# A change to a kernel

A Trainium2 kernel in Tile. Each change is traced through the code before it is run; then its result is given, and at the end why.

## The inputs

From the reference program:

~~~python
kernel_name = 'mk_sandwich_d2_jaxref_r4_1eff1b'
~~~

The reference program's inputs, by name, type and shape:

~~~text
L0_attn_x: float32 [8, 1024, 256]
L0_attn_Wq1: float32 [256, 256]
L0_attn_Wq2: float32 [256, 256]
L0_attn_Wk1: float32 [256, 256]
L0_attn_Wk2: float32 [256, 256]
L0_attn_Wv: float32 [256, 512]
L0_attn_Wo: float32 [512, 256]
L0_attn_lq1: float32 [16, 16]
L0_attn_lk1: float32 [16, 16]
L0_attn_lq2: float32 [16, 16]
L0_attn_lk2: float32 [16, 16]
L0_ffn_W1: float32 [1024, 256]
L0_ffn_b1: float32 [1024]
L0_ffn_W2: float32 [256, 1024]
L0_ffn_b2: float32 [256]
L1_attn_W1: float32 [256, 512]
L1_attn_b1: float32 [512]
L1_attn_W2: float32 [256, 256]
L1_attn_b2: float32 [256]
L1_attn_conv_shared_weight: float32 [16, 15]
L1_ffn_gate_w: float32 [16, 256]
L1_ffn_gate_b: float32 [16]
L1_ffn_We1: float32 [16, 256, 128]
L1_ffn_be1: float32 [16, 128]
L1_ffn_We2: float32 [16, 128, 256]
L1_ffn_be2: float32 [16, 256]
L1_ffn_We3: float32 [16, 256, 128]
L1_ffn_be3: float32 [16, 128]
L1_ffn_ws1: float32 [256, 256]
L1_ffn_bs1: float32 [256]
L1_ffn_ws2: float32 [256, 256]
L1_ffn_bs2: float32 [256]
L1_ffn_ws3: float32 [256, 256]
L1_ffn_bs3: float32 [256]
~~~

## The kernel

This version passes the check below. Parts that the changes do not touch are left out, as marked.

~~~python
import math
from contextlib import ExitStack
import concourse.bass as bass
import concourse.tile as tile
from concourse import mybir
from concourse.bass import ds
from concourse.masks import make_causal_mask, make_identity
from concourse._compat import with_exitstack
F32 = mybir.dt.float32
BF16 = mybir.dt.bfloat16
F32R = mybir.dt.float32r
I32 = mybir.dt.int32
U32 = mybir.dt.uint32
AF = mybir.ActivationFunctionType
ALU = mybir.AluOpType
AX = mybir.AxisListType
PSUM = bass.MemoryType.PSUM
P = 128
EPS = 1e-5
LAM_INIT = 0.8 - 0.6 * math.exp(-0.3 * 11)
NEG = -1e30
@with_exitstack
# ... lines 23 to 31 left out
):
    nc = tc.nc
    B, T, D = x.shape
    NB = T // P
    ND = D // P
    H, HD = lq1.shape
    VD = 2 * HD
    HC = P // VD
    NHC = H // HC
    FF = F1.shape[0]
    NF = FF // P
    TAPS = cw.shape[1]
    PAD = TAPS // 2
    E = gate_w.shape[0]
    NG = 4
    TG = 512
    GB = TG // P
    NGRP = T // TG
    const = ctx.enter_context(tc.tile_pool(name="const", bufs=1))
    small = ctx.enter_context(tc.tile_pool(name="small", bufs=3))
    dram = ctx.enter_context(tc.tile_pool(name="dram", bufs=1, space=bass.MemoryType.DRAM))
    x1 = dram.tile([B, T, D], F32, name="x1")
    f1d = dram.tile([P, ND, FF], F32, name="f1d")
    f2d = dram.tile([P, NF, D], F32, name="f2d")
    wall = dram.tile([E, P, 3 * D + 2], F32, name="wall")
    zd = dram.tile([B * T, D], F32, name="zd")
    xnd = [dram.tile([n * T, D], F32, name=f"xnd{k}") for k, n in enumerate((2, 2, 2, 1, 1))]
    yd = [
        dram.tile([(2 * n * NB + E - 1) * P, D], F32, name=f"yd{k}") for k, n in enumerate((2, 2, 2, 1, 1))
    ]
    ident = const.tile([P, P], F32, name="ident")
    make_identity(nc, ident)
    ident16 = const.tile([P, P], BF16, name="ident16")
    nc.vector.tensor_copy(ident16, ident)
    causal = const.tile([P, P], F32, name="causal")
    make_causal_mask(nc, causal, mask_val=NEG)
    ones = const.tile([P, P], F32, name="ones")
    nc.vector.memset(ones, 1.0)
    nhalf = const.tile([P, H], F32, name="nhalf")
    nc.vector.memset(nhalf, -0.5)
    NH = cw.shape[0]
    WB = 2 * P
    skew_rows = dram.tile([NH, P * WB], F32, name="skew")
# ... lines 75 to 78 left out
    def inv_std(var, n, tag):
        ve = small.tile([P, n], F32, tag=f"ve{tag}", name="ve")
        nc.gpsimd.tensor_scalar(ve, var, EPS, 1.0, ALU.add, ALU.mult)
        rstd = small.tile([P, n], F32, tag=f"rstd{tag}", name="rstd")
        nc.gpsimd.tensor_tensor(rstd, ve, nhalf[:, :n], ALU.pow)
        return rstd
    def ln_transposed(xb, n0, dst, c0, work, psum, xn_tag="xn", psum_tag="pt", xn_bufs=None):
        st = small.tile([P, GB, 6], F32, tag="lnst", name="lnst")
        mv = small.tile([P, GB, 2], F32, tag="lnmv", name="lnmv")
# ... lines 88 to 92 left out
        xn = work.tile([P, GB, D], F32, tag=xn_tag, name="xn", bufs=xn_bufs)
        for n in range(GB):
            nc.vector.tensor_scalar(
                xn[:, n, :], xb[:, n0 + n, :], mv[:, n, 0:1], rstd[:, n : n + 1],
                ALU.subtract, ALU.mult,
            )
        for dc in range(ND):
            pt = psum.tile([P, TG], F32, tag=psum_tag, name="pt")
# ... lines 101 to 108 left out
    def ln_halves(xb, n0, hi, lo, work, psum):
        st = small.tile([P, GB, 6], F32, tag="lnst", name="lnst")
        mv = small.tile([P, GB, 2], F32, tag="lnmv", name="lnmv")
# ... lines 112 to 116 left out
        xn = work.tile([P, GB, D], F32, tag="xn", name="xn")
# ... lines 118 to 122 left out
        for dc in range(ND):
            pt = psum.tile([P, TG], F32, tag="pt", name="pt")
            for n in range(GB):
                nc.tensor.transpose(
                    pt[:, n * P : (n + 1) * P], xn[:, n, dc * P : (dc + 1) * P], ident
                )
            nc.scalar.copy(hi[:, dc, :], pt)
            nc.vector.tensor_tensor(lo[:, dc, :], pt, hi[:, dc, :].bitcast(F32), ALU.subtract)
    def add_normed(y, xs, work, store=None):
        st = small.tile([P, 6], F32, tag="arst", name="arst")
        nc.vector.bn_stats(st, y)
        mv = small.tile([P, 2], F32, tag="armv", name="armv")
        nc.vector.bn_aggr(mv, st)
        rstd = inv_std(mv[:, 1:2], 1, "ar")
        yn = work.tile([P, D], F32, tag="yn", name="yn")
        nc.vector.tensor_scalar(yn, y, mv[:, 0:1], rstd, ALU.subtract, ALU.mult)
        nc.gpsimd.tensor_tensor(xs, xs, yn, ALU.add)
        if store is not None:
            nc.sync.dma_start(store, xs)
    nrow = NF + C1.shape[1] // P + 2 * E + 2 * (ws1.shape[1] // P)
    biasT = const.tile([P, nrow], F32, name="biasT")
    col = {}
    right = [ExitStack() for _ in range(3)]
    def on_right(k, name, bufs, **kw):
        return right[k].enter_context(tc.tile_pool(name=name, bufs=bufs, side="right", **kw))
# ... lines 148 to 153 left out
    with ExitStack() as L:
        wp = L.enter_context(tc.tile_pool(name="attn_w", bufs=1))
        p1 = L.enter_context(tc.tile_pool(name="attn_1", bufs=1))
        p2 = L.enter_context(tc.tile_pool(name="attn_2", bufs=2))
        p3 = L.enter_context(tc.tile_pool(name="attn_3", bufs=3))
        ps_s = L.enter_context(tc.tile_pool(name="ps_s", bufs=3, space=PSUM))
        ps_v = L.enter_context(tc.tile_pool(name="ps_v", bufs=1, space=PSUM))
        causal16 = wp.tile([P, GB, P], BF16, name="causal16")
        for n in range(GB):
            nc.vector.tensor_copy(causal16[:, n, :], causal)
        NQ = H // 2
        VC = VD - 1
        def pm_tile(name):
            return ps_m.tile([P, 512], F32, tag="pm", name=name)
        WQ = r1.tile([P, ND, NQ // 2, 2, 4, HD], F32, name="WQ")
        WK = r1.tile([P, ND, NQ // 2, 2, 4, HD], F32, name="WK")
        scale = 1.0 / math.sqrt(HD)
        for m, (wq, wk) in enumerate(((Wq1, Wk1), (Wq2, Wk2))):
            for w, dst, s in ((wq, WQ, scale), (wk, WK, 1.0)):
                stage = p2.tile([P, ND, D], F32, tag="e", bufs=4, name="stage")
# ... lines 174 to 183 left out
        WV = r1.tile([P, ND, H, VD], F32, name="WV")
        nc.scalar.dma_start(WV.rearrange("p c h v -> p c (h v)"), Wv.rearrange("(c p) e -> p c e", p=P))
        for dc in range(ND):
            vm = small.tile([P, H], F32, tag="hmu", name="vm")
            nc.vector.tensor_reduce(vm, WV[:, dc, :, :], AX.X, ALU.add)
            nc.vector.tensor_scalar_mul(vm, vm, 1.0 / VD)
            nc.vector.tensor_tensor(
                WV[:, dc, :, :], WV[:, dc, :, :],
                vm.unsqueeze(2).to_broadcast([P, H, VD]), ALU.subtract,
            )
        WO = q1.tile([P, NHC, D], F32, name="WO")
        nc.scalar.dma_start(WO, Wo.rearrange("(c p) e -> p c e", p=P))
        ones_r = const.tile([P, P], F32R, name="ones_r")
        nc.vector.tensor_copy(ones_r, ones)
        lam_e = []
        for n, (lq, lk) in enumerate(((lq1, lk1), (lq2, lk2))):
            a = q2.tile([P, H, HD], F32, tag="w2", name="lama")
            c = q2.tile([P, H, HD], F32, tag="w2", name="lamb")
            for t, src in ((a, lq), (c, lk)):
                nc.sync.dma_start(
                    t.rearrange("p h d -> p (h d)"),
                    src.rearrange("h d -> (h d)").partition_broadcast(P),
                )
            nc.vector.tensor_mul(a, a, c)
            s = p1.tile([P, H], F32, tag="lams", name="lams")
            nc.vector.tensor_reduce(s, a, AX.X, ALU.add)
            e = p1.tile([P, H], F32, tag=f"lame{n}", name="lame")
            nc.scalar.activation(e, s, AF.Exp)
            lam_e.append(e)
        nlam = const.tile([P, H], F32, name="nlam")
        nc.vector.tensor_sub(nlam, lam_e[1], lam_e[0])
        nc.vector.tensor_scalar_add(nlam, nlam, -LAM_INIT)
        def bias_columns():
            rows = q2.tile([nrow, P], F32, tag="w2", name="brows")
# ... lines 218 to 224 left out
            ):
                n = ap.shape[0]
                nc.sync.dma_start(rows[at : at + n, :], ap)
                col[name] = at
                at += n
            pt = pm_tile("pt")
            nc.tensor.transpose(pt[:, :nrow], rows, ident[:nrow, :nrow])
            nc.vector.tensor_copy(biasT, pt[:, :nrow])
        now, waiting, count = [0], [], [0]
        def lazily(fn, columns, first, due):
            count[0] += 1
            waiting.append((now[0] + due, count[0], now[0] + first, columns, fn))
        def catch_up(room):
            for item in sorted(waiting):
                due, _, first, columns, fn = item
                if first <= now[0] and (due <= now[0] or columns <= room):
                    waiting.remove(item)
                    room -= columns
                    fn()
        xnTs, Vs, Os, quads, maxima = {}, {}, {}, {}, {}
        def ln_group(b, g):
            xa = r2.tile([P, GB, D], F32, tag="xa", name="xa")
# ... lines 247 to 249 left out
            st = small.tile([P, GB, 6], F32, tag="lnst", name="lnst")
            mv = small.tile([P, GB, 2], F32, tag="lnmv", name="lnmv")
            rstd = []
            def stats(n):
                nc.vector.bn_stats(st[:, n, :], xa[:, n, :])
            def power():
                for n in range(GB):
                    nc.vector.bn_aggr(mv[:, n, :], st[:, n, :])
                rstd.append(inv_std(mv[:, :, 1], GB, "ln"))
            def normalize(n):
                nc.vector.tensor_scalar(
                    xa[:, n, :], xa[:, n, :], mv[:, n, 0:1], rstd[0][:, n : n + 1],
                    ALU.subtract, ALU.mult,
                )
# ... lines 264 to 269 left out
            xnT = r2.tile([P, ND, TG], F32, tag=f"xnT{g}", bufs=1, name="xnT")
# ... lines 271 to 279 left out
        def values(b, n):
            V = p2.tile([P, H, VD], F32, tag="V", bufs=15, name="V")
# ... lines 282 to 293 left out
        def queries_keys(b, a):
            for W, k, g in ((WK, "K", 0), (WQ, "Q", 0), (WQ, "Q", 1), (WK, "K", 1)):
                C = r1.tile([P, 2, TG], F32R, tag=f"{k}C{g}", name=f"{k}C")
                compact[b, a, k, g] = C
                w = TG // 2 if g == 0 and W is WQ else TG
                raw = r1.tile([P, TG], F32, tag="raw", name="raw")
                for t0 in range(0, TG, w):
                    tok = slice(t0, t0 + w)
                    pq = pm_tile("pq")
                    for dc in range(ND):
# ... lines 304 to 317 left out
        def spread_rows(b, c, k, g):
            src = compact[b, c // 2, k, g]
            dst = p3.tile([P, 2, TG], F32R, tag=f"{k}{g}", bufs=2 + (k == "QK"[1 - g]), name=k)
            quads.setdefault((b, c), {})[k, g] = dst
            for p in range(2):
                rows = slice(64 * (c % 2) + 32 * p, 64 * (c % 2) + 32 * p + 32)
                d = dst[:, p, :].bitcast(F32).rearrange("(r s) t -> r s t", s=4)
                for s in range(4):
                    half = s % 2 if k == "Q" else s // 2
                    nc.sync.dma_start(d[:, s, :], src[rows, half, :].bitcast(F32))
            yield
        def max_rows(b, c):
            nmx, low, high = maxima.pop((b, c))
            hl = p2.tile([P, 4, 2, NB], F32R, tag="hl", name="hl")
            nc.vector.tensor_tensor(nmx[:, :, 1:], nmx[:, :, 1:], low[:, :, 1:], ALU.min)
            nc.vector.tensor_tensor(
                nmx[:, :, GB + 1 :], nmx[:, :, GB + 1 :], high[:, :, 1:], ALU.min
            )
            nc.vector.tensor_copy(hl[:, :, 0, :], nmx)
            nc.vector.tensor_tensor(hl[:, :, 1, :], nmx, hl[:, :, 0, :].bitcast(F32), ALU.subtract)
            yield
            pt = pm_tile("pt")
            nc.tensor.transpose(
                pt[: 8 * NB, :P], hl.bitcast(F32).rearrange("p m s i -> p (m s i)"), ident
            )
            mt = p2.tile([8 * NB, P], F32, tag="mt", name="mt")
            nc.scalar.copy(mt, pt[: 8 * NB, :P])
            M = p2.tile([P, T], F32R, tag="M", name="M")
            for m in range(4):
                for s in range(2):
                    r0 = (2 * m + s) * NB
                    nc.sync.dma_start(
                        M[32 * m + s : 32 * m + s + 1, :].bitcast(F32), mt[r0 : r0 + NB, :]
                    )
            quads[b, c]["M"] = M
            yield
        def attn_out(b, g):
            O, done = Os.pop((b, g)), []
            def head_norm(n):
                o = O[:, n, :, :]
                sq = q2.tile([P, H, VD], F32, tag="w2", name="hsq")
                var = small.tile([P, H], F32, tag="hvar", name="hvar")
                rstd = []
                def squares():
                    nc.vector.tensor_reduce(o[:, :, VC], o[:, :, :VC], AX.X, ALU.add, negate=True)
                    lazily(lambda: nc.scalar.activation(sq, o, AF.Square), 0, 1, 1)
                    lazily(variance, 700, 2, 3)
                def variance():
                    nc.vector.tensor_reduce(var, sq, AX.X, ALU.add)
                    nc.vector.tensor_scalar_mul(var, var, 1.0 / VD)
                    rstd.append(inv_std(var, H, "h"))
                    lazily(scale, 700, 2, 2)
                def scale():
                    nc.vector.tensor_scalar_mul(rstd[0], rstd[0], 1.0 - LAM_INIT)
                    nc.vector.tensor_tensor(
                        o, o, rstd[0].unsqueeze(2).to_broadcast([P, H, VD]), ALU.mult
                    )
                    done.append(n)
                lazily(squares, 600, (0, 1, 3, 6)[n], (0, 3, 5, 10)[n])
            for n in range(GB):
                head_norm(n)
            yield
            for n in range(GB):
                pt = pm_tile("pt")
                assert n in done
                of = O[:, n, :, :].rearrange("p h v -> p (h v)")
                for c in range(NHC):
                    nc.tensor.transpose(
                        pt[:, c * P : (c + 1) * P], of[:, c * P : (c + 1) * P], ident
                    )
                mT = q3.tile([P, NHC, P], F32, tag="mT", name="mT")
                nc.scalar.copy(mT.rearrange("p c q -> p (c q)"), pt)
                merged[b, g * GB + n] = mT
                yield
        merged = {}
        def project(b, i):
            xr = q2.tile([P, D], F32, tag="xr", name="xr")
# ... lines 395 to 401 left out
            y = q2.tile([P, D], F32, tag="y", name="y")
            nc.scalar.copy(y, py[:, :D])
            mv = small.tile([P, 2], F32, tag="armv", name="armv")
            rstd = []
            def stats():
                st = small.tile([P, 6], F32, tag="arst", name="arst")
                nc.vector.bn_stats(st, y)
                nc.vector.bn_aggr(mv, st)
                rstd.append(inv_std(mv[:, 1:2], 1, "ar"))
                lazily(add, 400, 1, 3)
            def add():
                nc.vector.tensor_scalar(y, y, mv[:, 0:1], rstd[0], ALU.subtract, ALU.mult)
                nc.gpsimd.tensor_tensor(xr, xr, y, ALU.add)
                nc.sync.dma_start(x1[b, i * P : (i + 1) * P, :], xr)
            lazily(stats, 600, 1, 3)
            yield
        def ternary(W, dst, tag):
            rows, cols = W.shape[0] // P, W.shape[1] // P
            src = [(r, c) for r in range(rows) for c in range(0, cols, 2)]
            ab = small.tile([P, len(src)], F32, tag=f"tab{tag}", bufs=1, name="tern_ab")
            hs = small.tile([P, 1], F32, tag=f"ths{tag}", bufs=1, name="tern_hs")
            nhs = small.tile([P, 1], F32, tag=f"tnhs{tag}", bufs=1, name="tern_nhs")
            def load(n):
                r, c = src[n]
                w = r1.tile([P, 2 * P], F32, tag="tw", name="tern_w")
                nc.sync.dma_start(w, W[r * P : (r + 1) * P, c * P : (c + 2) * P])
                return w
# ... lines 429 to 437 left out
            s1 = small.tile([P, 1], F32, tag="tern_s", bufs=1, name="tern_s")
# ... lines 439 to 441 left out
            sc = small.tile([P, 1], F32, tag=f"tsc{tag}", bufs=1, name="tern_sc")
# ... lines 443 to 448 left out
            def signs(n):
                w = load(n)
                lo = r1.tile([P, 2 * P], F32, tag="tlo", name="tern_lo")
                wt = r1.tile([P, 2 * P], F32, tag="tt", name="tern_t")
                def compare():
                    nc.vector.tensor_scalar(lo, w, nhs, None, ALU.is_lt)
                    nc.vector.scalar_tensor_tensor(wt, w, hs, lo, ALU.is_gt, ALU.subtract)
                lazily(compare, 800, 1, 1)
                return wt
            wt = signs(0)
            yield
            for n, (r, c) in enumerate(src):
# ... lines 461 to 465 left out
                to = r1.tile([P, 2, P], F32, tag="tlo", name="tern_o")
# ... lines 467 to 471 left out
        def filters():
            fw = p1.tile([NH, TAPS], F32, name="fw")
            nc.sync.dma_start(fw, cw)
            fm = p1.tile([NH, 1], F32, name="fm")
            fs = p1.tile([NH, 1], F32, name="fs")
            fg = r1.tile([P, WB], F32, tag="tlo", name="fg")[:NH, :]
# ... lines 478 to 495 left out
        def expert_rows(e):
            for k, W in ((0, We1), (D, We3)):
                nc.sync.dma_start(
                    wall[e, :, k : k + D].rearrange("p (c i) -> p c i", c=ND),
                    W[e].rearrange("(c p) i -> p c i", p=P),
                )
            nc.sync.dma_start(wall[e, :, 2 * D : 3 * D], We2[e])
            for k, c in ((3 * D, "e1"), (3 * D + 1, "e3")):
                nc.sync.dma_start(wall[e, :, k : k + 1], biasT[:, col[c] + e : col[c] + e + 1])
            yield
        order = [(b, c) for b in range(B) for c in range(NQ)]
        units = [
# ... lines 508 to 514 left out
            [(7, 512, 384), (5, 512, 128)],
            [(i, i * P, P) for i in range(GB, NB)],
            [],
        ]
# ... lines 519 to 521 left out
        NS_ = len(blocks)
        assert len(units) == NS_ and NB == 2 * GB and TG == 512
        assert sorted(p for u in units for p in u) == sorted(
            (i, k0, w) for i in range(NB) for k0, w in [(i * P, P)] + [
                (k, min(512, i * P - k)) for k in range(0, i * P, 512)
            ]
# ... lines 528 to 531 left out
        LEAD = NS_ + 4
        def score_banks():
            return ps_s.tile([P, 2, 512], F32, tag="sc", name="sc")
        def max_scores(u, p):
            b, c = order[u // NS_]
            parts = units[u % NS_]
            quad = quads[b, c]
            if u % NS_ == 0 and p == 0:
                maxima[b, c] = tuple(
                    p2.tile([P, 4, n], F32, tag=f"nmx{k}", name="nmx")
                    for k, n in enumerate((NB, NB, NB - GB))
                )
            if not parts:
                return
            diag = parts[0][1] == parts[0][0] * P
            sc = score_banks()
            if diag:
                for r in range(2):
                    nc.tensor.matmul(
                        sc[:, r, :], ident16, causal16.rearrange("p n q -> p (n q)"),
                        start=True, stop=False,
                    )
            at_ = 0
            for i, k0, w in parts:
                for r in range(2):
                    rows = slice(64 * r, 64 * r + 64)
                    nc.tensor.matmul(
                        sc[:, r, at_ : at_ + w],
                        quad["Q", i // GB][rows, p, (i % GB) * P : (i % GB + 1) * P],
                        quad["K", k0 // TG][rows, p, k0 % TG : k0 % TG + w],
                        start=not diag, stop=(not diag or i == parts[-1][0]),
                    )
                at_ += w
            maps = slice(2 * p, 2 * p + 2)
            if diag:
                i = parts[0][0]
                nc.vector.tensor_reduce(
                    maxima[b, c][0][:, maps, i : i + GB],
                    sc.rearrange("p m (n q) -> p m n q", q=P), AX.X, ALU.max, negate=True,
                )
                return
            at_ = 0
            for i, k0, w in parts:
                k = 1 if k0 == 0 else 2
                nc.vector.tensor_reduce(
                    maxima[b, c][k][:, maps, i if k == 1 else i - GB],
                    sc[:, :, at_ : at_ + w], AX.X, ALU.max, negate=True,
                )
                at_ += w
        def step_parts(t):
            g, kbs = blocks[t % NS_]
            at_ = 0
            for kb in kbs:
                q0 = max(0, (kb - GB * g) * P)
                yield kb, at_, q0
                at_ += TG - q0
        def exponentials(t, p):
            b, c = order[t // NS_]
            g = blocks[t % NS_][0]
            quad = quads[b, c]
            sc = score_banks()
            cols = diag = 0
            for kb, at_, q0 in step_parts(t):
                w = TG - q0
                qs = slice(g * TG + q0, (g + 1) * TG)
                for r in range(2):
                    rows = slice(64 * r, 64 * r + 64)
                    nc.tensor.matmul(
                        sc[:, r, at_ : at_ + w],
                        quad["K", kb // GB][rows, p, (kb % GB) * P : (kb % GB + 1) * P],
                        quad["Q", g][rows, p, q0:],
                        start=True, stop=False,
                    )
                for r in range(2):
                    rows = slice(64 * p + 32 * r, 64 * p + 32 * r + 2)
                    nc.tensor.matmul(
                        sc[:, r, at_ : at_ + w], ones_r[rows, :], quad["M"][rows, qs],
                        start=False, stop=True,
                    )
                cols = at_ + w
                diag += kb >= GB * g
            e = p2.tile([P, 2, TG], F32, tag="e", bufs=4, name="e")
            nc.scalar.activation(e[:, :, :cols], sc[:, :, :cols], AF.Exp)
            for k in range(diag):
                sq = e[:, :, k * P : (k + 1) * P]
# ... lines 617 to 623 left out
        def products(t, es):
# ... lines 625 to 627 left out
            if kbs[0] == 0:
                accs[t // NS_, g] = ps_v.tile([P, TG], F32, tag="acc", name="acc")
            acc = accs[t // NS_, g]
            for kb, at_, q0 in step_parts(t):
                for r in range(4):
                    nc.tensor.matmul(
                        acc[32 * r : 32 * r + 32, q0:], Vs[b, kb][:, 2 * c + r // 2, :],
                        es[r // 2][:, r % 2, at_ : at_ + TG - q0],
                        start=(kb == 0), stop=(last and kb == kbs[-1]),
                    )
            if last:
                oT = p2.tile([P, TG], F32, tag="oT", bufs=1, name="oT")
                nc.scalar.copy(oT, acc)
                accs[t // NS_, g] = oT
        def combine(n, g):
            b, c = order[n]
            if c == 0:
                Os[b, g] = q2.tile([P, GB, H, VD], F32, tag=f"O{g}", name="O")
# ... lines 646 to 649 left out
            op = p2.tile([P, GB, 4, VD], F32, tag="op", bufs=2, name="op")
            nc.scalar.copy(op.rearrange("p n m v -> p (n m v)"), pt)
            def maps():
                r = p2.tile([P, GB, 4], F32, tag="r", name="r")
# ... lines 654 to 670 left out
        def at(n, s, it):
            plan.setdefault(n * NS_ + s, []).append(it)
        def spread(it, places):
            for n, s in places:
                at(n, s, it)
        def later(make, *args):
            def run():
                yield from make(*args)
            return run()
        NQT = len(order)
# ... lines 681 to 715 left out
        before = [None]
# ... lines 717 to 733 left out
        def outputs_left(t):
            while t <= max(plan) or waiting:
                step(t)
                yield
                t += 1
        free_at = total - 2 * NS_ + 2
        with tc.manual_schedule():
            bias_columns()
            for t in range(min(plan), total + 6):
                if t == free_at:
                    right[1].close()
                    f1 = on_right(2, "ffn_1", 1)
                    F1T = f1.tile([P, ND, FF], F32R, name="F1T")
                    F2T = f1.tile([P, NF, D], F32R, name="F2T")
# ... lines 748 to 752 left out
    xpool = ctx.enter_context(tc.tile_pool(name="x", bufs=1, reuse_waits="tile"))
    X = []
    for b in range(B):
        xb = xpool.tile([P, NB, D], F32, tag=f"x{b}", name=f"x{b}")
        X.append(xb)
    def load_x(b):
        half = NB // 2
        for h in range(2):
            nc.sync.dma_start(
                X[b][:, h * half : (h + 1) * half, :],
                x1[b, h * half * P : (h + 1) * half * P, :].rearrange("(n p) d -> p n d", p=P),
            )
    load_x(0)
    lw = ctx.enter_context(tc.tile_pool(name="late_w", bufs=1))
    FB2 = lw.tile([P, D], F32, name="FB2")
    nc.sync.dma_start(FB2, fb2.partition_broadcast(P))
    C1s = lw.tile([P, ND, 2 * D], F32, name="C1s")
    nc.sync.dma_start(C1s, C1.rearrange("(c p) e -> p c e", p=P))
    C2s = lw.tile([P, ND, D], F32, name="C2s")
    nc.sync.dma_start(C2s, C2.rearrange("(c p) e -> p c e", p=P))
    band = lw.tile([P, cw.shape[0], P], F32, name="band")
    nc.sync.dma_start(band, skewed)
    ones_r2 = lw.tile([2, P], F32R, name="ones_r2")
    nc.vector.tensor_copy(ones_r2, ones[:2, :])
    CB1r = lw.tile([2, 2 * D], F32R, name="CB1r")
    CB2r = lw.tile([2, D], F32R, name="CB2r")
    def conv_biases():
        for bias, r in ((cb1, CB1r), (cb2, CB2r)):
            n = bias.shape[0]
            raw = q2.tile([1, n], F32, tag="w2", name="cbraw")
            hi = q2.tile([1, n], F32R, tag="w2", name="cbhi")
            lo = q3.tile([1, n], F32R, tag="mT", name="cblo")
# ... lines 785 to 791 left out
    S1 = lw.tile([P, ND, ws1.shape[1]], F32, name="S1")
    S3 = lw.tile([P, ND, ws1.shape[1]], F32, name="S3")
    NS = ws2.shape[0] // P
    S2 = lw.tile([P, NS, D], F32, name="S2")
    EB2 = lw.tile([E + 1, D], F32, name="EB2")
    GBs = lw.tile([P, E], F32, name="GBs")
    gw = lw.tile([E, D], F32, name="gw")
    gwT = lw.tile([P, ND, E], F32, name="gwT")
    def load_experts():
        nc.gpsimd.dma_start(S1, ws1.rearrange("(c p) e -> p c e", p=P))
        nc.gpsimd.dma_start(S3, ws3.rearrange("(c p) e -> p c e", p=P))
        nc.gpsimd.dma_start(S2, ws2.rearrange("(c p) e -> p c e", p=P))
        nc.gpsimd.dma_start(EB2[:E, :], be2)
        nc.gpsimd.dma_start(EB2[E : E + 1, :], bs2.rearrange("(o d) -> o d", o=1))
        nc.gpsimd.dma_start(GBs, gate_b.partition_broadcast(P))
        nc.gpsimd.dma_start(gw, gate_w)
    with ExitStack() as L:
        ps_t = L.enter_context(tc.tile_pool(name="fps_t", bufs=1, space=PSUM))
        ps_h = L.enter_context(tc.tile_pool(name="fps_h", bufs=2, space=PSUM))
        ps_y = L.enter_context(tc.tile_pool(name="fps_y", bufs=4, space=PSUM))
        NQF = B * NGRP
        normed_, inner_, outer_ = {}, {}, {}
        def group_norm(q):
            b, n0 = q // NGRP, (q % NGRP) * GB
            st = f2.tile([P, GB, 6], F32, tag="flst", name="lnst")
            mv = f2.tile([P, GB, 2], F32, tag="flmv", name="lnmv")
# ... lines 818 to 824 left out
            xn = f1.tile([P, GB, D], F32, tag="xn", name="xn")
# ... lines 826 to 831 left out
            hi = f2.tile([P, ND, TG], F32R, tag="xh", name="xh")
            lo = f2.tile([P, ND, TG], F32R, tag="xl", name="xl")
            normed_[q] = (hi, lo)
            for dc in range(ND):
                pt = ps_t.tile([P, TG], F32, tag="pt", name="pt")
# ... lines 837 to 843 left out
        def first(k):
            q, f = divmod(k, NF)
            ph = ps_h.tile([P, TG], F32, tag="ph", name="ph")
# ... lines 847 to 854 left out
            gl = f2.tile([P, TG], F32, tag="gl", name="gl")
            nc.scalar.activation(gl, ph, AF.Gelu, bias=fb, scale=1.0)
            hh = f3.tile([P, TG], F32R, tag="hh", name="hh")
            nc.scalar.activation(hh, ph, AF.Gelu, bias=fb, scale=1.0)
            inner_[k] = (hh, gl)
        def low_half(k):
            hh, gl = inner_[k]
            hl = f2.tile([P, TG], F32R, tag="hl", name="hl")
            nc.vector.tensor_tensor(hl, gl, hh.bitcast(F32), ALU.subtract)
            inner_[k] = (hh, hl)
        def second(k):
            q, f = divmod(k, NF)
            if f == 0:
                outer_[q] = [ps_y.tile([P, 2, D], F32, tag="py", name="py") for _ in range(2)]
# ... lines 869 to 878 left out
        def group_sums(q, j):
            y = f1.tile([P, 2, D], F32, tag="y", name="y")
            st = f3.tile([P, 2, 6], F32, tag="frst", name="arst")
            mv = f3.tile([P, 2, 2], F32, tag="frmv", name="armv")
# ... lines 883 to 924 left out
        def others():
            yield from outputs_left(total + 6)
            load_x(B - 1)
            load_experts()
            yield
            yield from conv_biases()
# ... lines 931 to 940 left out
    with ExitStack() as L:
        p1 = L.enter_context(tc.tile_pool(name="last_1", bufs=1, reuse_waits="tile"))
        p2 = L.enter_context(tc.tile_pool(name="last_2", bufs=2, reuse_waits="tile"))
        ps_t = L.enter_context(tc.tile_pool(name="lps_t", bufs=2, space=PSUM))
        ps_h = L.enter_context(tc.tile_pool(name="lps_h", bufs=3, space=PSUM))
        ps_y = L.enter_context(tc.tile_pool(name="lps_y", bufs=3, space=PSUM))
        spans = [(b, 2) for b in range(0, B - 2, 2)] + [(B - 2, 1), (B - 1, 1)]
        group_of = {b: g for g, (b0, n) in enumerate(spans) for b in range(b0, b0 + n)}
        MB = 2 * NB
        ML = 2 * MB + E - 1
        EG = E // NG
        pt = ps_t.tile([P, TG], F32, tag="pt", name="pt")
# ... lines 953 to 957 left out
        tri = p1.tile([P, NG, NG], F32, name="tri")
# ... lines 959 to 961 left out
        rev = p1.tile([P, E], F32, name="rev")
        for e in range(E):
            nc.vector.memset(rev[:, e : e + 1], float(E - e))
        ahead = p1.tile([P, P], F32, name="ahead")
# ... lines 966 to 969 left out
        def ramp(n, step, base, each, name):
            i = p1.tile([P, P], I32, tag="ramp", name="ramp")[:, :n]
            nc.gpsimd.iota(i, pattern=[[step, n]], base=base, channel_multiplier=each)
            f = p1.tile([P, n], F32, name=name)
            nc.vector.tensor_copy(f, i)
            return f
# ... lines 976 to 978 left out
        def bc(a, n):
            return a.unsqueeze(2).to_broadcast([P, a.shape[1], n])
        def layer_stats(xb, n0):
            st = small.tile([P, GB, 6], F32, tag="lnst", name="lnst")
            mv = small.tile([P, GB, 2], F32, tag="lnmv", name="lnmv")
            for n in range(GB):
                nc.vector.bn_stats(st[:, n, :], xb[:, n0 + n, :])
            for n in range(GB):
                nc.vector.bn_aggr(mv[:, n, :], st[:, n, :])
            return mv
        def layer_norm(xb, n0, mv, rstd):
            xn = p2.tile([P, GB, D], F32, tag="xn", name="xn")
            for n in range(GB):
                nc.vector.tensor_scalar(
                    xn[:, n, :], xb[:, n0 + n, :], mv[:, n, 0:1], rstd[:, n : n + 1],
                    ALU.subtract, ALU.mult,
                )
            return xn
        def turned(xn, dst):
            for dc in range(ND):
                pt = ps_t.tile([P, TG], F32, tag="pt", name="pt")
                for n in range(GB):
                    nc.tensor.transpose(
                        pt[:, n * P : (n + 1) * P], xn[:, n, dc * P : (dc + 1) * P], ident
                    )
                nc.scalar.copy(dst[:, dc, :], pt)
                yield
        normed = {}
        def conv_norm(b):
            xnT = normed[b] = p2.tile([P, ND, T], F32, tag="cxT", name="cxT")
            for g in range(NGRP):
                mv = layer_stats(X[b], g * GB)
                yield
                rstd = inv_std(mv[:, :, 1], GB, "ln")
                yield
                xn = layer_norm(X[b], g * GB, mv, rstd)
                yield
                yield from turned(xn, xnT[:, :, g * TG : (g + 1) * TG])
# ... lines 1017 to 1022 left out
        gated = [p1.tile([P, D // 32 + 1, 64], F32, name=f"gated{k}") for k in range(2)]
        halves = [p1.tile([P, 2, D + 32], F32, name=f"halves{k}") for k in range(2)]
        for t_ in gated + halves:
            nc.gpsimd.memset(t_, 0.0)
        def conv(b, after):
            xnT = normed.pop(b)
            cT = p1.tile([P, ND, T], F32, tag="cT", name="cT")
            NW = len(windows)
            ys = {}
            def gate_columns(w):
                i0 = windows[w][0]
                ph = ps_h.tile([P, 2, D], F32, tag="ph", name="ph")
                pf = ph.rearrange("p s d -> p (s d)")
                for dc in range(ND):
                    nc.tensor.matmul(
                        pf, xnT[:, dc, i0 : i0 + P], C1s[:, dc, :], start=(dc == 0), stop=False
                    )
                nc.tensor.matmul(pf, ones_r2, CB1r, start=False, stop=True)
                ag = halves[w % 2]
                nc.scalar.activation(ag[:, 1, 16 : D + 16], ph[:, 1, :], AF.Tanh, scale=0.5)
                nc.scalar.copy(ag[:, 0, 16 : D + 16], ph[:, 0, :])
            def gate_product(w):
                a, g = (halves[w % 2][:, k, :].rearrange("p (q c) -> p q c", c=32) for k in range(2))
                nc.vector.scalar_tensor_tensor(
                    gated[w % 2][:, :, :32], g, 1.0, a, ALU.add, ALU.mult
                )
            def taps(w):
                i0, o0, o1 = windows[w]
                xg = gated[w % 2].rearrange("p q c -> p (q c)")
                pc = ps_y.tile([P, ND, D], F32, tag="py", name="pc")
# ... lines 1053 to 1063 left out
            def project_(n):
                py = ps_y.tile([P, 512], F32, tag="py", name="py")
                for a in range(ND):
                    nc.tensor.matmul(
                        py[:, :D], cT[:, a, n * P : (n + 1) * P], C2s[:, a, :],
                        start=(a == 0), stop=False,
                    )
                nc.tensor.matmul(py[:, :D], ones_r2, CB2r, start=False, stop=True)
                y = p1.tile([P, D], F32, tag="cy", bufs=3, name="cy")
                nc.scalar.copy(y, py[:, :D])
                ys[n] = [y]
            def moments(n):
                st = small.tile([P, 6], F32, tag="cvst", name="arst")
                nc.vector.bn_stats(st, ys[n][0])
                mv = small.tile([P, 2], F32, tag="cvmv", name="armv")
                nc.vector.bn_aggr(mv, st)
                ys[n].append(mv)
            def power(n):
                ys[n].append(inv_std(ys[n][1][:, 1:2], 1, "cv"))
            def add(n):
                y, mv, rstd = ys.pop(n)
                nc.vector.tensor_scalar(y, y, mv[:, 0:1], rstd, ALU.subtract, ALU.mult)
                nc.vector.tensor_tensor(X[b][:, n, :], X[b][:, n, :], y, ALU.add)
# ... lines 1087 to 1112 left out
        def gates(b):
            g = group_of[b]
            b0, n = spans[g]
            if b == b0:
                groups[g] = {
                    "blocks": n * NB,
                    "pick": [
                        p2.tile([P, MB, E], F32, tag=f"pick{r}", name="pick") for r in range(2)
                    ],
                    "w": [
                        p2.tile([P, MB], F32, tag=f"w{r}", bufs=3, name="w") for r in range(2)
                    ],
                    "M": p1.tile([P, MB, E], F32, tag="M", name="M"),
# ... lines 1126 to 1128 left out
        def gate_part(b, G, s, nb):
# ... lines 1130 to 1138 left out
            xnT = p1.tile([P, ND, TG], F32, tag="xnT", name="xnT")
            yield from turned(xn, xnT)
            pl = ps_t.tile([P, TG], F32, tag="pt", name="pl")
# ... lines 1142 to 1149 left out
            def t(shape, tag):
                return p2.tile(shape, F32, tag=f"g_{tag}", name=f"g_{tag}")
# ... lines 1152 to 1226 left out
            pc = ps_t.tile([P, TG], F32, tag="pt", name="pc")
            for n in range(GB):
                nc.tensor.transpose(pc[: E + 1, n * P : (n + 1) * P], cb[:, n, :], ident)
            cbT = p1.tile([E + 1, TG], F32, tag="cbT", name="cbT")
            nc.scalar.copy(cbT, pc[: E + 1, :])
            yield
            for n in range(GB):
                tok = slice(n * P, (n + 1) * P)
                py = ps_y.tile([P, 512], F32, tag="py", name="py")
# ... lines 1236 to 1240 left out
                z = p1.tile([P, D], F32, tag="z", bufs=2, name="z")
# ... lines 1242 to 1246 left out
        def shared(xnT, j):
            ps = []
            for W in (S1, S3):
                ph = ps_h.tile([P, TG], F32, tag="ph", name="ph")
# ... lines 1251 to 1257 left out
            sl = p1.tile([P, TG], F32, tag="sl", name="sl")
            nc.scalar.activation(sl, ps[0], AF.Silu, bias=biasT[:, b1 : b1 + 1], scale=1.0)
            hT = p1.tile([P, TG], F32, tag=f"hs{j}", name="hs")
            nc.scalar.activation(hT, ps[1], AF.Identity, bias=biasT[:, b3 : b3 + 1], scale=1.0)
            return hT, sl
        def shared_product(hT, sl):
            nc.vector.tensor_tensor(hT, hT, sl, ALU.mult)
            return hT
        widths = {}
        def route(g, G):
            NGB = G["blocks"]
            LT = 2 * NGB + E - 1
            M = G["M"][:, :NGB, :]
            def t(shape, tag, dt=F32):
                pool = p1 if dt == F32 else p2
                n = shape[1] * (shape[2] if len(shape) > 2 else 1)
                w = widths.setdefault(tag, n)
                bufs = None if dt == F32 else 3
                a = pool.tile([P, w], dt, tag=f"r_{tag}", bufs=bufs, name=f"r_{tag}")[:, :n]
                if len(shape) == 2:
                    return a
                return a.rearrange("p (a b) -> p a b", b=shape[2])
            pr = ps_h.tile([P, 2, NGB * E], F32, tag="ph", name="pr")
# ... lines 1281 to 1344 left out
            pi = ps_y.tile([P, 512], F32, tag="py", name="pi")
            each = 2
            made = []
            def one_hot(k0):
                A = p2.tile([P, each, P], F32, tag="r_A", name="r_A")
# ... lines 1350 to 1353 left out
                C = p2.tile([P, each, ML], F32, tag="r_C", name="r_C")[:, :, :LT]
# ... lines 1355 to 1361 left out
            for k0 in range(0, 2 * NGB + each, each):
                if k0 < 2 * NGB:
                    made.append(one_hot(k0))
                if k0 > 0:
                    A, C = made.pop(0)
# ... lines 1367 to 1374 left out
        tiles = {}
        def fetch_tokens(g, i):
            G = groups[g]
            xs = p1.tile([P, D], F32, tag="xs", bufs=3, name="xs")
            nc.gpsimd.indirect_dma_start(
                out=xs, out_offset=None, in_=xnd[g],
                in_offset=bass.IndirectOffsetOnAxis(ap=G["token"][:, i : i + 1], axis=0),
                bounds_check=G["blocks"] * P - 1, oob_is_err=False,
            )
            tiles[g, i] = [xs]
        def fetch_weights(g, i):
            wt = p1.tile([P, wall.shape[2]], F32, tag="wt", bufs=4, name="wt")
            e = nc.sync.value_load(
                groups[g]["expert"][0:1, i : i + 1], min_val=0, max_val=E - 1
            )
            nc.sync.dma_start(wt, wall[ds(e, 1), :, :].rearrange("o p f -> p (o f)"))
            tiles[g, i].append(wt)
        def turn(g, i):
            xs = tiles[g, i][0]
            pt = ps_t.tile([P, TG], F32, tag="pt", name="pt")
            for dc in range(ND):
                nc.tensor.transpose(
                    pt[:, dc * P : (dc + 1) * P], xs[:, dc * P : (dc + 1) * P], ident
                )
            xT = p1.tile([P, D], F32, tag="xT", bufs=2, name="xT")
            nc.scalar.copy(xT, pt[:, :D])
            tiles[g, i][0] = xT
        def inner(g, i):
            xT, wt = tiles[g, i]
            ph = ps_h.tile([P, 2, D], F32, tag="ph", name="ph")
# ... lines 1405 to 1411 left out
            h = p1.tile([P, 2, P], F32, tag="th", bufs=2, name="th")
# ... lines 1413 to 1419 left out
        def tile_product(g, i):
            h = tiles[g, i][0]
            hT = p1.tile([P, P], F32, tag="thT", bufs=2, name="thT")
            nc.vector.tensor_tensor(hT, h[:, 0, :], h[:, 1, :], ALU.mult)
            tiles[g, i][0] = hT
        def outer(g, i):
            hT, wt = tiles.pop((g, i))
            py = ps_y.tile([P, 512], F32, tag="py", name="py")
            nc.tensor.matmul(py[:, :D], hT, wt[:, 2 * D : 3 * D], start=True, stop=True)
            y = p1.tile([P, D], F32, tag="ty", bufs=2, name="ty")
            nc.scalar.copy(y, py[:, :D])
            nc.scalar.dma_start(yd[g][i * P : (i + 1) * P, :], y)
        def expert_tiles(g):
            LT = 2 * groups[g]["blocks"] + E - 1
            stages = (
                (0, outer), (1, tile_product), (2, inner), (3, turn),
                (4, fetch_weights), (6, fetch_tokens),
            )
            for i in range(-6, LT):
                for d, stage in stages:
                    if 0 <= i + d < LT:
                        stage(g, i + d)
                yield
        def collect(g, n):
            G = groups[g]
            rows = []
            for r in range(2):
                y = p1.tile([P, D], F32, tag=f"gy{r}", bufs=2, name="gy")
# ... lines 1448 to 1453 left out
            z = p1.tile([P, D], F32, tag="gz", bufs=4, name="gz")
# ... lines 1455 to 1461 left out
            st = small.tile([P, 6], F32, tag="arst", name="arst")
            nc.vector.bn_stats(st, z)
            mv = small.tile([P, 2], F32, tag="armv", name="armv")
# ... lines 1465 to 1472 left out
        def collected(g):
            NGB = groups[g]["blocks"]
            its = [collect(g, n) for n in range(NGB)]
            for k in range(NGB + 3):
                for n in range(k - 3, k + 1):
                    if 0 <= n < NGB:
                        next(its[n], None)
                yield
        def weave(*streams):
            todo = [[0, n, it] for it, n in streams]
            while todo:
                s = min(todo, key=lambda s: s[0] / s[1])
                s[0] += 1
                if next(s[2], todo) is todo or s[0] == s[1]:
                    todo.remove(s)
        def chain(*its):
            for it in its:
                yield from it()
        def later_(make, g):
            yield from make(g) if make is not route else route(g, groups[g])
        def count_tiles(g):
            return 2 * spans[g][1] * NB + E + 5
        def count_route(g):
            return 9 + 8 * spans[g][1]
# ... lines 1497 to 1531 left out
_INS = [
# ... lines 1533 to 1540 left out
def _build(inputs):
# ... lines 1542 to 1547 left out
    for name in _INS:
        a = _np.ascontiguousarray(inputs[name])
        arrays[f"in_{name}_dram"] = a
        args.append(
            nc.dram_tensor(
# ... lines 1553 to 1556 left out
    args.append(
        nc.dram_tensor(
# ... lines 1559 to 1564 left out
def kernel(**inputs):
    from concourse.bass_utils import run_bass_kernel_spmd as _run
    nc, arrays = _build(inputs)
    r = _run(nc, [arrays], core_ids=[0])
    return r.results[0]["out_0_dram"]
~~~

## The check

Each version is built for the chip and then run in the instruction-level simulator with its race detector on. The run must end, and the outputs must be finite and agree with the reference within bounds. A version can fail by a data race, a semaphore race, a deadlock, NaN or inf, wrong values, a read of memory that it has not written, or a refusal by the build. The simulator fills memory that was never written with NaN and refuses most reads of bytes that still belong to an earlier tile. Tile gives a tile its slot at its first write; tiles of one tag take their slots in the order in which the code first writes them, while other ready work may be reordered; a deadlock over slots is found when the kernel is built. The race detector takes semaphore waits and drains, with what follows from them, as order. Queue order serves between TensorE's matmuls and transposes, except in the row-tile case below; on another engine it does not order a compute instruction's write after an earlier compute instruction's read, whatever the distance. It also counts as data races, when nothing orders them, two engines on one PSUM bank and 32-partition quadrant, reads included; two matmuls from different row tiles of one tiling mode into one bank and quadrant; and two Pool instructions in which different Q7 cores both read or both write the same 16 partitions, the cores being counted from each operand's start partition. A wait on an engine's compute instruction covers its earlier compute instructions. Most reads of SBUF or PSUM bytes last written under another tensor's name are refused, padding included.

## Change 1, to the kernel above

~~~diff
--- before.py
+++ after.py
@@ -61,10 +61,8 @@
     ]
     ident = const.tile([P, P], F32, name="ident")
     make_identity(nc, ident)
-    ident16 = const.tile([P, P], BF16, name="ident16")
-    nc.vector.tensor_copy(ident16, ident)
-    causal = const.tile([P, P], F32, name="causal")
-    make_causal_mask(nc, causal, mask_val=NEG)
+    ident_r = const.tile([P, P], F32R, name="ident_r")
+    nc.vector.tensor_copy(ident_r, ident)
     ones = const.tile([P, P], F32, name="ones")
     nc.vector.memset(ones, 1.0)
     nhalf = const.tile([P, H], F32, name="nhalf")
@@ -158,9 +156,10 @@
         p3 = L.enter_context(tc.tile_pool(name="attn_3", bufs=3))
         ps_s = L.enter_context(tc.tile_pool(name="ps_s", bufs=3, space=PSUM))
         ps_v = L.enter_context(tc.tile_pool(name="ps_v", bufs=1, space=PSUM))
-        causal16 = wp.tile([P, GB, P], BF16, name="causal16")
-        for n in range(GB):
-            nc.vector.tensor_copy(causal16[:, n, :], causal)
+        causal_r = wp.tile([P, P], F32R, name="causal_r")
+        causal = p2.tile([P, P], F32, tag="e", bufs=4, name="causal")
+        make_causal_mask(nc, causal, mask_val=NEG)
+        nc.vector.tensor_copy(causal_r, causal)
         NQ = H // 2
         VC = VD - 1
         def pm_tile(name):
@@ -193,8 +192,19 @@
             )
         WO = q1.tile([P, NHC, D], F32, name="WO")
         nc.scalar.dma_start(WO, Wo.rearrange("(c p) e -> p c e", p=P))
-        ones_r = const.tile([P, P], F32R, name="ones_r")
-        nc.vector.tensor_copy(ones_r, ones)
+        chosen = wp.tile([P, 2, P], F32R, name="chosen")
+        Ms = [p1.tile([P, T], F32R, tag=f"M{k}", name="M") for k in range(2)]
+        for p in range(2):
+            mine = small.tile([P, 1], F32, tag="mine", name="mine")
+            nc.vector.tensor_reduce(
+                mine, ident.rearrange("p (h w) -> p h w", h=2)[:, :, 2 * p : 2 * p + 2], AX.XY,
+                ALU.add,
+            )
+            nc.vector.tensor_scalar(chosen[:, p, :], ones, mine, None, ALU.mult)
+            nc.vector.tensor_scalar(
+                Ms[p].rearrange("p (n q) -> p n q", q=P),
+                ones.unsqueeze(1).to_broadcast([P, NB, P]), 0.0, None, ALU.mult,
+            )
         lam_e = []
         for n, (lq, lk) in enumerate(((lq1, lk1), (lq2, lk2))):
             a = q2.tile([P, H, HD], F32, tag="w2", name="lama")
@@ -342,13 +352,11 @@
             )
             mt = p2.tile([8 * NB, P], F32, tag="mt", name="mt")
             nc.scalar.copy(mt, pt[: 8 * NB, :P])
-            M = p2.tile([P, T], F32R, tag="M", name="M")
+            M = Ms[(b * NQ + c) % 2]
             for m in range(4):
                 for s in range(2):
-                    r0 = (2 * m + s) * NB
-                    nc.sync.dma_start(
-                        M[32 * m + s : 32 * m + s + 1, :].bitcast(F32), mt[r0 : r0 + NB, :]
-                    )
+                    r0, r1_ = (2 * m + s) * NB, 64 * (m % 2) + 2 * (m // 2) + s
+                    nc.sync.dma_start(M[r1_ : r1_ + 1, :].bitcast(F32), mt[r0 : r0 + NB, :])
             quads[b, c]["M"] = M
             yield
         def attn_out(b, g):
@@ -546,11 +554,14 @@
             diag = parts[0][1] == parts[0][0] * P
             sc = score_banks()
             if diag:
-                for r in range(2):
-                    nc.tensor.matmul(
-                        sc[:, r, :], ident16, causal16.rearrange("p n q -> p (n q)"),
-                        start=True, stop=False,
-                    )
+                for k in range(2):
+                    for r in range(2):
+                        rows = slice(64 * (r ^ k), 64 * (r ^ k) + 64)
+                        nc.tensor.matmul(
+                            sc[:, r, :].rearrange("p (n q) -> p n q", q=P), ident_r[rows, :],
+                            causal_r[rows, :].unsqueeze(1).to_broadcast([64, GB, P]),
+                            start=(k == 0), stop=False,
+                        )
             at_ = 0
             for i, k0, w in parts:
                 for r in range(2):
@@ -603,9 +614,9 @@
                         start=True, stop=False,
                     )
                 for r in range(2):
-                    rows = slice(64 * p + 32 * r, 64 * p + 32 * r + 2)
+                    rows = slice(64 * r, 64 * r + 64)
                     nc.tensor.matmul(
-                        sc[:, r, at_ : at_ + w], ones_r[rows, :], quad["M"][rows, qs],
+                        sc[:, r, at_ : at_ + w], chosen[rows, p, :], quad["M"][rows, qs],
                         start=False, stop=True,
                     )
                 cols = at_ + w
~~~

### Trace

1. The diff, hunk by hunk.
 - Constants: `ident16` (BF16) and the const `causal` go; `ident_r` [128,128] F32R comes.
 - Attention pools: `causal16` [128,4,128] BF16 goes; `causal_r` [128,128] F32R comes, filled from a temporary `causal` in p2 under tag "e", bufs=4.
 - Weights: `ones_r` goes; `chosen` [128,2,128] F32R, `Ms` (two p1 tiles, tags M0 and M1) and small `mine` come.
 - `max_rows`: M is now a fixed tile `Ms[(b * NQ + c) % 2]`, with new row numbers.
 - `max_scores`: one 128-row mask matmul per bank becomes two 64-row matmuls per bank.
 - `exponentials`: the max term contracts 64 rows, `64 * r` on, with `chosen` in place of a 2-row slice of `ones_r`.

2. New constant `ident_r`. It is written by `nc.vector.tensor_copy(ident_r, ident)`, an SBUF-to-SBUF copy with F32R output, the form that the removed `tensor_copy(ones_r, ones)` used. `make_identity(nc, ident)` stands above it. Every printed use of `ident16` and `ones_r` is replaced in the diff. Any use in the left-out lines is not visible and is not guessed at.

3. `causal` in tag "e". Is the slot sound? It is first written by `make_causal_mask`, read by `tensor_copy(causal_r, causal)`, and never read again in the printed lines. The four `stage` tiles of the same tag come later, each [128, ND, D], so the slot is already larger than 512 bytes. The fifth "e" tile waits for the release of `causal`, whose only reader is that copy, placed before it. No cycle forms.

4. `chosen` and `mine`. For p=0 the reduce sums `ident` columns {0,1} and {64,65}, so `mine` is 1 on partitions 0, 1, 64, 65 and 0 elsewhere. For p=1 the columns are 2, 3, 66, 67. The view is [128,2,2], reduced over XY to [128,1] in fp32. `chosen[:, p, :]` is then ones on those partitions and zero elsewhere; all 128 partitions are written. `Ms[p]` is written over all T columns with `ones * 0`, with NB*P = T, so no row of M is left unwritten before the 64-row matmul reads it. A NaN from an unwritten row times zero is thereby excluded.

5. Rows of M. `r1_ = 64 * (m % 2) + 2 * (m // 2) + s`. m=0: rows 0, 1. m=1: rows 64, 65. m=2: rows 2, 3. m=3: rows 66, 67. Maps are numbered by `maps = slice(2 * p, 2 * p + 2)`, so m = 2p + r, and `exponentials` for (p, r) contracts rows 64r to 64r+63 with `chosen` nonzero at 64r+2p+s. For p=1, r=1 that is 66 and 67, which is m=3. The values agree, high part and low part both.

6. Does the fixed M lose protection compared with two slots? Order (b, c) number n uses M of n%2, as two rotating slots would. The write to M of n+2 is a write after the reads of n on the same tile, which Tile's dependency tracking orders with semaphores. The reuse distance of two is unchanged, and the old third tile already had to wait for the first one's readers. Rows outside the eight DMA rows stay zero.

7. Space per partition: const and wp lose 256 + 512 + 1024 + 512 bytes and gain 512 + 512 + 1024; the M storage stays two tiles. `mine` adds three small slots. Growth is small or negative, so no sum is needed.

8. `exponentials`. The first matmul of bank r takes rows `64 * r`, 64 of them; the added one takes `rows = slice(64 * r, 64 * r + 64)` too. So bank r receives only row tile 64r here, in one tiling mode. Queue order serves. This place becomes more regular than the 32-row tiles it replaces.

9. `max_scores`, diagonal branch. `sc` is [128, 2, 512] fp32, so r=0 and r=1 are two 2 KiB banks. The four new matmuls, in issue order:
 - k=0, r=0: rows 0–63, bank 0, start=True.
 - k=0, r=1: rows 64–127, bank 1, start=True.
 - k=1, r=0: `64 * (0 ^ 1)` = 64, rows 64–127, bank 0, start=False.
 - k=1, r=1: rows 0–63, bank 1, start=False.
 Operand shapes: stationary [64,128], moving [64,4,128] with a step-0 middle dim, 512 output columns in one bank. These are legal, and the sum over both halves gives the whole mask.

10. Question: what orders the k=0 and the k=1 write into one bank? Bank 0, all four quadrants (128 output partitions), receives row tile 0 and then row tile 64, both in the 64-row tiling mode. Queue order between TensorE instructions does not reach across row tiles of one tiling mode in one bank and quadrant. The Trainium skill's PSUM page says that different row tiles may not access one bank at the same time and that software has to synchronise them; it records such pairs raising the collision error or giving wrong sums. Tile supplies only queue order between two TensorE instructions, and no line here adds a wait. In between stands only k=0, r=1, in row tile 64: it shares a tile with the third matmul, but says nothing of the first one's completion in tile 0. Nothing closes this suspicion.

11. The same recurs in the lines after. The score matmul `rows = slice(64 * r, 64 * r + 64)` writes bank 0 from row tile 0 just after k=1, r=0 wrote bank 0 from row tile 64; bank 1 has the mirror case. In the replaced code the mask was a full 128-row matmul, of another tiling mode than the 64-row scores, and each bank had only one 64-row tile. The change thus creates the forbidden pair.

12. How often is it met? Every unit whose first part satisfies `parts[0][1] == parts[0][0] * P` takes this branch; the printed unit `[(i, i * P, P) for i in range(GB, NB)]` starts with (4, 512, 128), and 512 = 4*128. That holds for each (b, c) and both p. It does not hinge on a rare schedule: the pair is unordered whenever the branch runs.

13. Weighing. The values of mask, selector and M rows are right on paper; slots and space hold. No build refusal shows in the printed lines: the new operands have legal shapes, and F32R 64-row matmuls occur already. The first fault to be met is the unordered pair of matmuls from row tiles 0 and 64 into one bank and quadrant, in the first diagonal unit. The forecast is a data race on PSUM.

Verdict before the run: it fails with a data race (chance of passing: 7 in 100).

### Result

The version failed with a data race.

~~~text
PsumBankConflict: PSUM bank conflict (core 0): PE WRITE(sc_412) and the earlier PE WRITE(sc_412) both use PSUM bank 2, partitions 0-31, and nothing orders them: the earlier instruction is PE instruction #54 and engine PE is only synchronized with PE instructions through #49. PSUM collision: two Tensor Engine matmuls from different row tiles (stationary operands at SBUF partitions 0 and 64, tiling mode 64x128) write the same PSUM bank quadrant (partitions 0-127 and 0-127) without ordering. The PE array runs different row tiles of one tiling mode concurrently; on trn2 this is NRT error 1004 (PSUM_COLLISION) at 4 or more fp32 columns per matmul and silently wrong sums at 1-2 columns.
Prior Instruction I-413 :  PE Matmult wait:S[DVE_49]>=74 out=[dt.float32@sc_412_set:[[1024, 128], [1, 512]]] in=[dt.float32r@causal_r_127_set:[[128, 64], [0, 4], [1, 128]], dt.float32r@ident_r_83_set:[[128, 64], [1, 128]]] start_tensor_calc=True stop_tensor_calc=False tile_size=(64, 128) tile_position=(0, 0) 
Current Instruction I-415 :  PE Matmult out=[dt.float32@sc_412_set:[[1024, 128], [1, 512]]] in=[dt.float32r@causal_r_127_set+8192:[[128, 64], [0, 4], [1, 128]], dt.float32r@ident_r_83_set+8192:[[128, 64], [1, 128]]] start_tensor_calc=False stop_tensor_calc=False tile_size=(64, 128) tile_position=(64, 0) 
~~~

## Trying a fix

Steps 9 to 11 found this fault. I-413 is the `k=0, r=0` mask matmul at partition 0, I-415 the `k=1, r=0` one at 64; both write `sc_412`, bank 2, in mode 64x128. PE instruction #54 is unordered, synchronization reaching only #49. Each bank needs its mask from one matmul outside the 64-row mode; the score matmuls after it then bring a single row tile per bank.

~~~diff
--- before.py
+++ after.py
@@ -555,12 +555,10 @@
             sc = score_banks()
             if diag:
-                for k in range(2):
-                    for r in range(2):
-                        rows = slice(64 * (r ^ k), 64 * (r ^ k) + 64)
-                        nc.tensor.matmul(
-                            sc[:, r, :].rearrange("p (n q) -> p n q", q=P), ident_r[rows, :],
-                            causal_r[rows, :].unsqueeze(1).to_broadcast([64, GB, P]),
-                            start=(k == 0), stop=False,
-                        )
+                for r in range(2):
+                    nc.tensor.matmul(
+                        sc[:, r, :].rearrange("p (n q) -> p n q", q=P), ident_r,
+                        causal_r.unsqueeze(1).to_broadcast([P, GB, P]),
+                        start=True, stop=False,
+                    )
             at_ = 0
             for i, k0, w in parts:
~~~

Each bank receives one 128-row mask matmul and then score matmuls from row tile `64 * r` alone, the sequence of tiling modes that the passing kernel had. The single contraction over `ident_r` and `causal_r` yields the whole mask, and no tile is added. The F32R selector, the zeroed `Ms` and the new row numbers were never exercised past this fault, so a hidden value or ordering error there remains the main risk, though their arithmetic agrees. Chance of passing: 87 in 100.

The patched version passed the check.

The pass confirms that the patch cures the race; it was not run on a chip. It gives up the change's 64-row mask matmuls, while `ident_r`, `causal_r`, `chosen` and `Ms` stay. "Each bank needs its mask from one matmul outside the 64-row mode" is too strong: two 64-row matmuls from the row tile of that bank's score matmuls would do, with both halves of the mask on its partitions. No other printed place shows the slip.

## Why change 1 failed

The deciding rule, in the message and on the Trainium skill's PSUM page, is that row tiles of one tiling mode run concurrently, so queue order does not keep two of them apart in one bank and quadrant. Before the change, the full 128-row mask matmul and the 64-row scores differed in tiling mode, which protected these lines. A chip is harmed: the skill page reports error 1004 for such pairs at four or more fp32 columns; these write 512.

The trace in hindsight. The forecast was right. Step 10 decided it, on the bank and row-tile list of step 9. Step 11's second pair, mask k=1 in row tile 64 then the score matmul in row tile 0 of bank 0, is not in the message, since the run stopped earlier; by the same rule it is a fault, and the patched version lacks it. The patched version leaves the fixed `Ms`, `chosen` and the new rows of M alone, so its pass agrees with steps 4 to 6 and 8, though no run tested those hunks alone. Step 2 left uses of the removed names in left-out lines open; the pass shows no trouble from them. Step 12 picked the printed diagonal unit, with earlier units left out.

To carry over. When a full-height accumulating matmul is split into pieces of 64 or 32 rows, list the start partition of every matmul into each PSUM bank, the later ones of the group included: unordered pieces from different row tiles of one tiling mode may not share a bank and quadrant.
